# A change to a kernel

A Trainium2 kernel in raw Bass for eight cores. Each change is traced through the code before it is run; then its result is given, and at the end why.

## The inputs

From the reference program:

~~~python
kernel_name = 'mk_seq_postln_d1_jaxref_r8_ed8a14'
~~~

The reference program's inputs, by name, type and shape, before any split over the cores:

~~~text
L0_attn_hidden_states: float32 [2, 1024, 512]
L0_attn_Wq: float32 [4096, 512]
L0_attn_Wk: float32 [1024, 512]
L0_attn_Wv: float32 [1024, 512]
L0_attn_Wo: float32 [512, 4096]
L0_ffn_W_base: float32 [512, 512]
L0_ffn_b_base: float32 [512]
L0_ffn_W_router: float32 [8, 512]
L0_ffn_b_router: float32 [8]
L0_ffn_lora_A: float32 [8, 512, 16]
L0_ffn_lora_B: float32 [8, 16, 512]
~~~

## The kernel

This version passes the check below. Parts that the changes do not touch are left out, as marked.

~~~python
from contextlib import ExitStack
import concourse.bass as bass
from concourse import mybir
from concourse.alu_op_type import AluOpType as ALU
ACT = mybir.ActivationFunctionType
AX = mybir.AxisListType
F32 = mybir.dt.float32
F32R = mybir.dt.float32r
BF16 = mybir.dt.bfloat16
P = 128
N_CORES = 8
EPS = 1e-5
# ... lines 13 to 15 left out
BANK = 512
def attention_ffn(nc, xT, x, wq, wk, wv, wo, b_base, b_router, cosT, sinT, edges, inv_ranks, out):
    I, _, E = x.shape
    G = wo.shape[0]
    C = E // P
    S = cosT.shape[1]
    T = S // P
    D = P
    H = wo.shape[1] * 2
    TV = T - 1
    KEYS = TV * P
    HP = H * P
    BLOCK = 32
    BLOCKS = P // BLOCK
    NEXP = b_router.shape[0]
    R = P
    RANK = R // NEXP
    SCALE = float(D) ** -0.5
    STEPS = G * I
# ... lines 35 to 39 left out
    rope_order = list(start_rope)
    for s in range(STEPS):
        what, n = ("q", s // 2 + 1) if s % 2 == 0 else ("k", s // 2 + 2)
        if n < G:
            rope_order += [(what, n, 0), (what, n, 1)]
    rope_at = {unit: r for r, unit in enumerate(rope_order)}
    def step_rope(s, half):
        if s < 0:
            return None
        return rope_at.get(("q", s // 2 + 1, half) if s % 2 == 0 else ("k", s // 2 + 2, half))
    MOVED_STEPS = range(1, STEPS - 4)
    def has_moved(s):
        return s in MOVED_STEPS
    def moved_until(s):
        return len([j for j in MOVED_STEPS if j < s])
# ... lines 55 to 58 left out
    def is_light(s):
        return step_rope(s, 0) is None
    def step_value(s):
        return s + 4 if s + 4 < 4 * PAIRS else None
    start_splits = [("wk", 0, 0), ("wv", 0, 0), ("wq", 0, 0), ("wq", 0, 1), ("wk", 1, 0), ("wq", 1, 0), ("wq", 1, 1),
                    ("wv", 1, 0)]
    step_splits = []
    for s in range(STEPS):
        n, todo = s // 2, []
        if s == STEPS - 3:
            todo += [("wo", G - 1, 0), ("wo", G - 1, 1)]
# ... lines 70 to 76 stand in the diff
            todo.append(("wv", s // 4 + 2, 0))
        step_splits.append(todo)
    split_order = start_splits + sum(step_splits, [])
    load_at = {w: i for i, w in enumerate(split_order)}
    FIRST_SPLITS = [(("wk", 0, 0), slice(0, 1)), (("wk", 0, 0), slice(1, C)),
# ... lines 82 to 87 stand in the diff
            return ctx.enter_context(nc.sbuf_tensor(name, shape, dt))
        def sem(name):
            return ctx.enter_context(nc.semaphore(name))
        x_hi, x_lo = sb("x_hi", [P, C, S], F32R), sb("x_lo", [P, C, S], F32R)
        y = sb("y", [P, I, E])
        k_hi, k_lo = sb("k_hi", [P, 2, S], F32R), sb("k_lo", [P, 2, S], F32R)
        q_hi, q_lo = sb("q_hi", [P, H, I, P], F32R), sb("q_lo", [P, H, I, P], F32R)
# ... lines 95 to 97 left out
        oT_hi, oT_lo = sb("oT_hi", [P, HP], F32R), sb("oT_lo", [P, HP], F32R)
        wq_hi, wq_lo = sb("wq_hi", [P, C, HP], F32R), sb("wq_lo", [P, C, HP], F32R)
        wk_hi, wk_lo = sb("wk_hi", [P, C, D], F32R), sb("wk_lo", [P, C, D], F32R)
# ... lines 101 to 103 left out
        rope_a, rope_s = sb("rope_a", [P, 2, BANK]), sb("rope_s", [P, 2, BANK])
        cos_sb, sin_sb = sb("cos_sb", [P, S]), sb("sin_sb", [P, S])
        mask = sb("mask", [P, I, KEYS], BF16)
        ident, ident_r = sb("ident", [P, P]), sb("ident_r", [P, P], F32R)
# ... lines 108 to 120 left out
        ps_s = ctx.enter_context(nc.psum_tensor("ps_s", [P, 2, 2 * BANK], F32))
        ps_t = ctx.enter_context(nc.psum_tensor("ps_t", [P, 2, BANK], F32))
        ps_o = ctx.enter_context(nc.psum_tensor("ps_o", [P, BANK], F32))
# ... lines 124 to 131 stand in the diff
        tables_in = [sem("tables_in0"), sem("tables_in1")]
        consts_in, edges_in = sem("consts_in"), sem("edges_in")
        k_chunk_in, v_chunks_in = sem("k_chunk_in"), sem("v_chunks_in")
        cleared, warmed, built = sem("cleared"), sem("warmed"), sem("built")
        xt_in = [sem(f"xt_in{i}") for i in range(len(X_PIECES))]
        y_in = sem("y_in")
        stage_in = [sem("stage_in0"), sem("stage_in1")]
        w_hi_done, w_split = sem("w_hi_done"), sem("w_split")
# ... lines 140 to 147 stand in the diff
        inverted, normed = sem("inverted"), sem("normed")
        pT_ready, pT_hi_done, pT_split = sem("pT_ready"), sem("pT_hi_done"), sem("pT_split")
        blocks_turned, moved, pM_hi_done, pM_split = (sem("blocks_turned"), sem("moved"), sem("pM_hi_done"),
                                                      sem("pM_split"))
        o_ready, oT_hi_done, oT_split = sem("o_ready"), sem("oT_hi_done"), sem("oT_split")
        wo_ready, y_added = sem("wo_ready"), sem("y_added")
        ln1_stats, ln1_mean, ln1_std, ln1_rstd, ln1_shift, ln1_done = (
            sem("ln1_stats"), sem("ln1_mean"), sem("ln1_std"), sem("ln1_rstd"), sem("ln1_shift"), sem("ln1_done"))
        y_turned, y_hi_done, y_split = sem("y_turned"), sem("y_hi_done"), sem("y_split")
        base_summed, end_hi_done, end_split = sem("base_summed"), sem("end_hi_done"), sem("end_split")
# ... lines 158 to 168 left out
        def weight(kind, n, half):
            if kind == "wk":
                return wk_hi[:], wk_lo[:], (C, D)
            if kind == "wv":
                return wv_hi[:], wv_lo[:], (C, 2 * D)
            if kind == "wq":
                cut = slice(half * 2 * D, (half + 1) * 2 * D)
                return wq_hi[:, :, cut], wq_lo[:, :, cut], (C, 2 * D)
            cut = slice(half * 2, half * 2 + 2)
            hi, lo = wo_of(n)
            return hi[:, cut], lo[:, cut], (2, E)
        def split_done(w):
            if w in split_first:
                return first_split, len(split_first) - split_first[::-1].index(w)
            return w_split, split_on_pool.index(w) + 1
        def raw_weights(w):
            a, b = weight(*w)[2]
            return stage[load_at[w] % 2][:, 0:a * b].rearrange("p (a b) -> p a b", a=a)
        def loaded(w):
            return stage_in[load_at[w] % 2], 16 * (load_at[w] // 2 + 1)
        def own(table):
            return table.rearrange("p (t k) -> p t k", k=P)[:, 0:T:T - 1, :]
# ... lines 191 to 193 left out
        def rope_bank(r):
            return startup_bank(r) if r < 6 else ps_m[:]
# ... lines 196 to 214 left out
        def _(sp):
            def load(i):
                kind, n, half = split_order[i]
                src = {"wq": wq, "wk": wk, "wv": wv, "wo": wo}[kind]
                src = src[n, half] if kind in ("wq", "wo") else src[n]
                if i >= 2:
                    sp.wait_ge(*split_done(split_order[i - 2]))
                sp.dma_start(stage[i % 2][:, 0:src.shape[1]], src).then_inc(stage_in[i % 2], 16)
            def load_x(i):
                half, cut = X_PIECES[i][0], slice(*X_PIECES[i][1:])
                sp.dma_start(x_raw[:, half, cut], xT[half][:, cut]).then_inc(xt_in[i], 16)
            def load_tables(half):
                cut = slice(half * BANK, (half + 1) * BANK)
                sp.dma_start(cos_sb[:, cut], cosT[:, cut]).then_inc(tables_in[half], 16)
                sp.dma_start(sin_sb[:, cut], sinT[:, cut]).then_inc(tables_in[half], 16)
            def move(s):
# ... lines 231 to 237 stand in the diff
                        sp.dma_start(p_moved[to, :, rows], p_blocks[rows, :, to]).then_inc(moved, 16)
            sp.dma_start(stage[0][:, 0:D], wk[0][:, 0:D]).then_inc(k_chunk_in, 16)
            load_x(0)
            sp.dma_start(stage[0][:, D:C * D], wk[0][:, D:C * D]).then_inc(stage_in[0], 16)
            for i in range(1, 4):
                load_x(i)
            sp.dma_start(stage[1][:, 0:C * D], wv[0][:, 0:C * D]).then_inc(v_chunks_in, 16)
            sp.dma_start(stage[1][:, C * D:], wv[0][:, C * D:]).then_inc(stage_in[1], 16)
# ... lines 246 to 267 left out
            for i in range(I):
                for a, part in enumerate(PARTS[i]):
                    sp.wait_ge(*((ln2_done, i + 1), (ln2_last, 1))[a])
                    sp.dma_start(out[i][:, part], y[:, i, part]).then_inc(stored, 16)
            sp.wait_ge(stored, 16 * parts_until(I))
        @block.gpsimd
        def _(pool):
# ... lines 275 to 309 stand in the diff
                hi, lo, src = ENDS[j]
                pool.wait_ge(s_ready, (STEPS - I) * H)
                if j == 2:
                    pool.wait_ge(y_added, STEPS - 2)
                else:
                    pool.wait_ge(consts_in, 16 * 3)
                nc.gpsimd.tensor_scalar(hi, src, 1.0, 1.0, ALU.mult, ALU.mult).then_inc(end_hi_done, 1)
                pool.wait_ge(end_hi_done, j + 1)
                nc.gpsimd.tensor_tensor(lo, src, hi.bitcast(F32), ALU.subtract).then_inc(end_split, 1)
            nc.gpsimd.memset(ident[:], 0.0).then_inc(built, 1)
# ... lines 320 to 333 left out
            for i in range(I):
                for e, at in enumerate((0, KEYS - P)):
                    first = (i * 2 + e) * P
                    nc.gpsimd.tensor_scalar(mask[:, i, at:at + P], p[:, 0, 0, first:first + P], 1.0, 1.0,
                                            ALU.mult, ALU.mult).then_inc(built, 1)
            split(*split_order[5])
            for h in range(H):
                norm(0, h)
# ... lines 342 to 360 stand in the diff
        def _(pe):
            def three(out_, a_hi, a_lo, b_hi, b_lo, first, last):
                nc.tensor.matmul(out_, a_hi, b_hi, start=first, stop=False)
                nc.tensor.matmul(out_, a_hi, b_lo, start=False, stop=False)
                return nc.tensor.matmul(out_, a_lo, b_hi, start=False, stop=last)
            def project(r):
                what, n, half = rope_order[r]
                bank = rope_bank(r)
# ... lines 369 to 388 left out
            def project_v(u):
                if u:
                    pe.wait_ge(*split_done(("wv", u // 4, 0)))
                bank = value_bank(u)
# ... lines 393 to 399 left out
                mm.then_inc(v_proj, 1)
            def scores(s, h):
                n, i, u = s // I, s % I, s * H + h
                if h % 2 == 0:
                    pe.wait_ge(qk_split, rope_at[("q", n, h // 2)] + 1)
# ... lines 405 to 411 stand in the diff
                    mm = three(ps_s[:, h % 2, col * P:(col + cnt) * P], q_hi[:, h, i, :], q_lo[:, h, i, :],
                               k_hi[:, n % 2, cut], k_lo[:, n % 2, cut], True, True)
                mm.then_inc(s_ready, 1)
            def turn_p(s, t):
                k = turned_until(s) + t
# ... lines 417 to 423 stand in the diff
                    mm = nc.tensor.transpose(ps_t[:, k % 2, h * P:(h + 1) * P], p[:, s % 2, h, t * P:(t + 1) * P],
                                             ident[:])
                mm.then_inc(pT_ready, 1)
            def times_v(s, t):
                k, j, n = turned_until(s) + t, KEYS_FROM[s % I] + t, s // I
                if t == 0:
                    if s % 4 == 0:
                        pe.wait_ge(v_split, 4 * (s // 4 + 1))
                    if s == STEPS - 1:
                        pe.wait_ge(masked, STEPS * H)
                    elif s:
                        pe.wait_ge(oT_split, s)
                cut = slice(n % 2 * D, (n % 2 + 1) * D)
                v = (slice(None), n // 2 % 2, j, cut)
                of_moved = has_moved(s) and t == TV - 1
                hi, lo = (pM_hi[:], pM_lo[:]) if of_moved else (pT_hi[:, k % 2, :], pT_lo[:, k % 2, :])
                pe.wait_ge(*((pM_hi_done, moved_until(s) + 1) if of_moved else (pT_hi_done, k + 1)))
                nc.tensor.matmul(out_bank(s), v_hi[v], hi, start=t == 0, stop=False)
                nc.tensor.matmul(out_bank(s), v_lo[v], hi, start=False, stop=False)
                pe.wait_ge(*((pM_split, moved_until(s) + 1) if of_moved else (pT_split, k + 1)))
                mm = nc.tensor.matmul(out_bank(s), v_hi[v], lo, start=False, stop=t == TV - 1)
                if t == TV - 1:
# ... lines 446 to 452 stand in the diff
                pe.wait_ge(*split_done(("wo", s // I, 1)))
                w_hi, w_lo = wo_of(s // I)
                for h in range(H):
# ... lines 456 to 533 left out
            project(4)
            scores(0, 0)
            scores(0, 1)
# ... lines 537 to 545 stand in the diff
                more = s + 1 < STEPS
# ... lines 547 to 555 stand in the diff
                    scores(s + 1, 1)
                if more and s and not is_light(s):
                    times_wo(s - 1)
# ... lines 559 to 561 left out
                times_v(s, 0)
                turn_p(s, 2)
                if not more:
# ... lines 565 to 587 stand in the diff
                turn_p(s, 5)
                if s == STEPS - 1:
                    turn_y(0, 0)
# ... lines 591 to 593 left out
                if value is not None:
                    pe.wait_ge(v_split, value + 1)
# ... lines 596 to 612 left out
            base(1, range(C // 2))
            turn_gated(1)
            base(1, range(C // 2, C))
# ... lines 616 to 631 stand in the diff
                src = rope_a[:, r % 2, :]
                if what == "k":
                    if n >= 2:
                        act.wait_ge(s_ready, (n - 1) * I * H)
                    nc.scalar.copy(k_hi[:, n % 2, half * BANK:(half + 1) * BANK], src).then_inc(qk_hi_done, 1)
                else:
                    if n:
                        act.wait_ge(s_ready, (n * I - 1) * H + 2 * half + 2)
                    nc.scalar.copy(q_hi[:, 2 * half:2 * half + 2], src.rearrange("p (h a t) -> p h a t", h=2, a=I))\
                        .then_inc(qk_hi_done, 1)
            def v_high(u):
                pair, j = u // 4, u % 4
                act.wait_ge(v_proj, u + 1)
                if pair >= 2:
                    act.wait_ge(o_ready, 4 * (pair - 1))
                nc.scalar.copy(v_hi[:, pair % 2, 2 * j:2 * j + 2, :], value_bank(u).rearrange("p (t d) -> p t d", t=2))\
                    .then_inc(v_hi_done, 1)
            def exp(s, h):
                act.wait_ge(negated, s * H + h + 1)
                nc.scalar.activation(p[:, s % 2, h, :], p[:, s % 2, h, :], ACT.Exp, bias=neg_max[:, s % 2, h:h + 1],
                                     scale=SCALE, accum_out=row_sum[:, s % 2, h:h + 1]).then_inc(exp_done, 1)
            def p_high(s, t):
                k = turned_until(s) + t
                act.wait_ge(pT_ready, k + 1)
# ... lines 656 to 663 stand in the diff
            def x_high(i):
                half, cut = X_PIECES[i][0], slice(*X_PIECES[i][1:])
                act.wait_ge(xt_in[i], 16)
                nc.scalar.copy(x_hi[:, cut, half * BANK:(half + 1) * BANK], x_raw[:, half, cut]).then_inc(xh_done, 1)
            def weights_high(j):
# ... lines 669 to 674 stand in the diff
                                     scale=rstd[:, 1:2]).then_inc(ln1_last, 1)
            def std_1(i):
                act.wait_ge(ln1_mean, i + 1)
# ... lines 678 to 687 left out
            def y_high(i, a):
                act.wait_ge(y_turned, parts_until(i, a) + 1)
                nc.scalar.copy(x_hi[:, chunks_of(i, a), i * P:(i + 1) * P],
                               turned(i, a).rearrange("p (c t) -> p c t", t=P)).then_inc(y_hi_done, 1)
            def g_high(i):
                act.wait_ge(g_turned, i + 1)
                nc.scalar.copy(q_hi[:, i, 0, :], inner_bank(i)[:, 0:P]).then_inc(g_hi_done, 1)
# ... lines 695 to 697 left out
            for i in range(1, 4):
                x_high(i)
            weights_high(2)
# ... lines 701 to 719 stand in the diff
            qk_high(4)
            v_high(2)
            qk_high(5)
            v_high(3)
# ... lines 724 to 779 stand in the diff
            shifted_1()
            y_high(1, 0)
            y_high(1, 1)
# ... lines 783 to 787 left out
        def _(dve):
            def x_low(i):
                half, cut = X_PIECES[i][0], slice(*X_PIECES[i][1:])
                dst = (slice(None), cut, slice(half * BANK, (half + 1) * BANK))
# ... lines 792 to 794 left out
            def weights_low(j):
                w, cut = FIRST_SPLITS[j]
                hi, lo, _ = weight(*w)
# ... lines 798 to 831 stand in the diff
                dve.wait_ge(rope_sin, r + 1)
                nc.vector.tensor_tensor(rope_a[:, r % 2, :], rope_a[:, r % 2, :], rope_s[:, r % 2, :], ALU.add)\
                    .then_inc(rope_sum, 1)
            def qk_low(r):
                what, n, half = rope_order[r]
                dve.wait_ge(rope_sum, r + 1)
                dve.wait_ge(qk_hi_done, r + 1)
                src = rope_a[:, r % 2, :]
                if what == "k":
                    dst = (slice(None), n % 2, slice(half * BANK, (half + 1) * BANK))
                    nc.vector.tensor_tensor(k_lo[dst], src, k_hi[dst].bitcast(F32), ALU.subtract)\
                        .then_inc(qk_split, 1)
                else:
                    dst = (slice(None), slice(2 * half, 2 * half + 2))
                    nc.vector.tensor_tensor(q_lo[dst], src.rearrange("p (h a t) -> p h a t", h=2, a=I),
                                            q_hi[dst].bitcast(F32), ALU.subtract).then_inc(qk_split, 1)
            def v_low(u):
                pair, j = u // 4, u % 4
                dst = (slice(None), pair % 2, slice(2 * j, 2 * j + 2))
# ... lines 851 to 853 left out
            def mask_max(s, h):
                u, j = s * H + h, s % 2
                dve.wait_ge(s_ready, u + 1)
                nc.vector.tensor_tensor_reduce(p[:, j, h, :], ps_s[:, h % 2, 0:KEYS], mask[:, s % I, :], 1.0, MASKED,
                                               ALU.add, ALU.max, row_max[:, j, h:h + 1]).then_inc(masked, 1)
                dve.wait_ge(masked, u + 1)
                nc.vector.tensor_scalar(neg_max[:, j, h:h + 1], row_max[:, j, h:h + 1], -SCALE, None, ALU.mult)\
                    .then_inc(negated, 1)
            def invert(s, h):
                dve.wait_ge(exp_done, s * H + h + 1)
                nc.vector.reciprocal(row_inv[:, s % 2, h:h + 1], row_sum[:, s % 2, h:h + 1]).then_inc(inverted, 1)
            def p_low(s, t):
                k = turned_until(s) + t
                dve.wait_ge(pT_hi_done, k + 1)
                nc.vector.tensor_tensor(pT_lo[:, k % 2, :], ps_t[:, k % 2, :], pT_hi[:, k % 2, :].bitcast(F32),
# ... lines 869 to 876 stand in the diff
            def add_y(s):
                dve.wait_ge(wo_ready, s + 1)
                if s >= I:
                    dve.wait_ge(y_added, s - 1)
                nc.vector.tensor_tensor(y[:, s % I, :], ps_m[:], y[:, s % I, :], ALU.add).then_inc(y_added, 1)
            def stats_1(i):
                for a in range(len(PARTS[i])):
                    if i == 0:
                        dve.wait_ge(y_added, STEPS - 1)
# ... lines 886 to 962 left out
            qk_low(2)
            rope(3)
            dve.wait_ge(built, BUILT)
# ... lines 966 to 982 stand in the diff
            qk_low(5)
            v_low(3)
            dve.wait_ge(y_in, 16)
# ... lines 986 to 998 stand in the diff
                    mask_max(s + 1, 0)
                p_low(s, 1)
# ... lines 1001 to 1006 stand in the diff
                    invert(s + 1, 1)
# ... lines 1008 to 1061 stand in the diff
            gate(0)
            stats_1(1)
            g_low(0)
            normalise_1(1)
# ... lines 1066 to 1079 left out
def kernel(**inputs):
# ... lines 1081 to 1084 left out
    x, wq, wk, wv, wo = (a["L0_attn_" + k] for k in ("hidden_states", "Wq", "Wk", "Wv", "Wo"))
    B, S, E = x.shape
    D = 128
    G, C, T = wk.shape[0] // D, E // P, S // P
    I = B * S // N_CORES // P
    PER = N_CORES // B
    lora_a = a["L0_ffn_lora_A"]
    NEXP, _, RANK = lora_a.shape
# ... lines 1093 to 1097 left out
    down[NEXP * RANK:NEXP * RANK + NEXP] = a["L0_ffn_W_router"]
    exponent = (np.arange(0, D, 2, dtype=np.float32) / np.float32(D)).astype(np.float32)
    power = np.power(10000.0, exponent.astype(np.float64)).astype(np.float32)
# ... lines 1101 to 1107 stand in the diff
    from_last = np.where(col <= row, np.float32(0), np.float32(MASKED)).astype(np.float32)
    shared = {
        "wq": np.concatenate([laid(wq, G, 2), laid(a["L0_ffn_W_base"], 1, 2)], 0),
# ... lines 1111 to 1117 left out
    for core in range(N_CORES):
        b, quarter = core // PER, core % PER
        first = quarter * I * P
        order = np.roll(np.arange(S), -(first + P))
        xb = x[b]
        ins = {
# ... lines 1124 to 1127 left out
            "cosT": cosT[:, order], "sinT": sinT[:, order],
            "edges": np.concatenate([from_next if quarter < PER - 1 else clear, from_last,
                                     from_next, from_last if quarter > 0 else clear], 1),
# ... lines 1131 to 1137 stand in the diff
    out = np.empty((B, S, E), np.float32)
    for core in range(N_CORES):
        b, first = core // PER, core % PER * I * P
# ... lines 1141 to 1144 left out
~~~

## The check

Each version is built for the chip and then run in the instruction-level simulator with its race detector on. The run must end, and the outputs must be finite and agree with the reference within bounds. A version can fail by a data race, a semaphore race, a deadlock, NaN or inf, wrong values, a read of memory that it has not written, or a refusal by the build. The simulator fills memory that was never written with NaN and refuses most reads of bytes that still belong to an earlier tile. The race detector takes semaphore waits and drains, with what follows from them, as order. Queue order serves between TensorE's matmuls and transposes, except in the row-tile case below; on another engine it does not order a compute instruction's write after an earlier compute instruction's read, whatever the distance. It also counts as data races, when nothing orders them, two engines on one PSUM bank and 32-partition quadrant, reads included; two matmuls from different row tiles of one tiling mode into one bank and quadrant; and two Pool instructions in which different Q7 cores both read or both write the same 16 partitions, the cores being counted from each operand's start partition. A wait on an engine's compute instruction covers its earlier compute instructions. Most reads of SBUF or PSUM bytes last written under another tensor's name are refused, padding included.

## Change 1, to the kernel above

~~~diff
--- before.py
+++ after.py
@@ -70,7 +70,7 @@
         elif s == STEPS - 2:
             todo += [("wq", G, 0), ("wq", G, 1)]
         elif s % 2 == 0:
-            todo += [("wo", n, 0), ("wo", n, 1), ("wk", n + 2, 0)]
+            todo += [("wk", n + 2, 0), ("wo", n, 0), ("wo", n, 1)]
         elif n + 2 < G:
             todo += [("wq", n + 2, 0), ("wq", n + 2, 1)]
         if s % 4 == 3 and s // 4 + 2 <= PAIRS:
@@ -82,6 +82,7 @@
                     (("wv", 0, 0), slice(0, C // 2)), (("wv", 0, 0), slice(C // 2, C))]
     split_first = [w for w, _ in FIRST_SPLITS]
     split_on_pool = [w for w in split_order if w not in split_first]
+    high_on_act = [w for w in sum(step_splits, []) if w[:2] != ("wq", G)]
     ctx = ExitStack()
     with ctx:
         def sb(name, shape, dt=F32):
@@ -124,8 +125,9 @@
         ps_m = ctx.enter_context(nc.psum_tensor("ps_m", [P, BANK], F32))
         p_flat = p[:, :, :, :].rearrange("p a h k -> p (a h k)")
         x_raw = p_flat[:, 2 * H * KEYS - C * S:].rearrange("p (a c t) -> p a c t", a=2, c=C)
-        p_blocks, p_moved = (b[:, 1, :].rearrange("p (h k) -> p h k", h=H) for b in (rope_a, rope_s))
-        pM_hi, pM_lo = oT_hi, oT_lo
+        p_blocks, p_moved = sb("p_blocks", [P, H, P]), sb("p_moved", [P, H, P])
+        pM_hi, pM_lo = sb("pM_hi", [P, HP], F32R), sb("pM_lo", [P, HP], F32R)
+        moved_flat = p_moved[:].rearrange("p h k -> p (h k)")
         gated = rope_a
         rest_hi, rest_lo = k_hi[:, G % 2, 0:E], k_lo[:, G % 2, 0:E]
         bias_hi, bias_lo = k_hi[:, G % 2, E:2 * E], k_lo[:, G % 2, E:2 * E]
@@ -140,8 +142,7 @@
         first_hi_done, first_split = sem("first_hi_done"), sem("first_split")
         xh_done, xl_done = sem("xh_done"), sem("xl_done")
         proj_ready = sem("proj_ready")
-        rope_cos, rope_swapped, rope_sin, rope_sum = (sem("rope_cos"), sem("rope_swapped"), sem("rope_sin"),
-                                                      sem("rope_sum"))
+        rope_cos, rope_sin, rope_sum = sem("rope_cos"), sem("rope_sin"), sem("rope_sum")
         qk_hi_done, qk_split = sem("qk_hi_done"), sem("qk_split")
         v_proj, v_hi_done, v_split = sem("v_proj"), sem("v_hi_done"), sem("v_split")
         s_ready, masked, negated, exp_done = sem("s_ready"), sem("masked"), sem("negated"), sem("exp_done")
@@ -231,7 +232,6 @@
                 sp.wait_ge(blocks_turned, moved_until(s) + 1)
                 if moved_until(s):
                     sp.wait_ge(pM_split, moved_until(s))
-                sp.wait_ge(rope_sum, step_rope(s - 1, 1) + 1)
                 for a in range(BLOCKS):
                     for b in range(BLOCKS):
                         rows, to = slice(a * BLOCK, (a + 1) * BLOCK), slice(b * BLOCK, (b + 1) * BLOCK)
@@ -275,35 +275,50 @@
             def split(kind, n, half):
                 hi, lo, _ = weight(kind, n, half)
                 src = raw_weights((kind, n, half))
-                if kind == "wk" and n:
-                    pool.wait_ge(proj_ready, rope_at[("k", n - 1, 1)] + 1)
-                if kind == "wq" and n:
-                    pool.wait_ge(proj_ready, rope_at[("q", n - 1, half)] + 1)
-                if kind == "wv" and n:
-                    pool.wait_ge(v_proj, 4 * n)
-                if kind == "wo" and n == G - 1:
-                    pool.wait_ge(proj_ready, len(rope_order))
-                elif kind == "wo" and n:
-                    pool.wait_ge(wo_ready, 2 * n)
-                pool.wait_ge(*loaded((kind, n, half)))
-                if kind == "wq" and n == G:
-                    for j in range(2):
-                        diagonal = src[:, 2 * half + j, j * P:(j + 1) * P]
-                        nc.gpsimd.tensor_tensor(diagonal, diagonal, ident[:], ALU.add).then_inc(base_summed, 1)
-                    pool.wait_ge(base_summed, 2 * (half + 1))
-                nc.gpsimd.tensor_scalar(hi, src, 1.0, 1.0, ALU.mult, ALU.mult).then_inc(w_hi_done, 1)
-                pool.wait_ge(w_hi_done, split_done((kind, n, half))[1])
+                if (kind, n, half) in high_on_act:
+                    pool.wait_ge(w_hi_done, split_done((kind, n, half))[1])
+                else:
+                    if kind == "wq" and n:
+                        pool.wait_ge(proj_ready, rope_at[("q", n - 1, half)] + 1)
+                    pool.wait_ge(*loaded((kind, n, half)))
+                    if kind == "wq" and n == G:
+                        pool.wait_ge(base_summed, half + 1)
+                    nc.gpsimd.tensor_scalar(hi, src, 1.0, 1.0, ALU.mult, ALU.mult).then_inc(w_hi_done, 1)
+                    pool.wait_ge(w_hi_done, split_done((kind, n, half))[1])
                 a = lo.shape[1] // 2
                 nc.gpsimd.tensor_tensor(lo[:, :a], src[:, :a], hi[:, :a].bitcast(F32), ALU.subtract)
                 nc.gpsimd.tensor_tensor(lo[:, a:], src[:, a:], hi[:, a:].bitcast(F32), ALU.subtract)\
                     .then_inc(w_split, 1)
+            def add_ident(half):
+                src = raw_weights(("wq", G, half))
+                pool.wait_ge(*loaded(("wq", G, half)))
+                for j in range(2):
+                    diagonal = src[:, 2 * half + j, j * P:(j + 1) * P]
+                    ins = nc.gpsimd.tensor_tensor(diagonal, diagonal, ident[:], ALU.add)
+                ins.then_inc(base_summed, 1)
+            def rotated(r):
+                pool.wait_ge(rope_sin, r + 1)
+                nc.gpsimd.tensor_tensor(rope_a[:, r % 2, :], rope_a[:, r % 2, :], rope_s[:, r % 2, :], ALU.add)\
+                    .then_inc(rope_sum, 1)
+            def qk_low(r):
+                what, n, half = rope_order[r]
+                pool.wait_ge(qk_hi_done, r + 1)
+                src = rope_a[:, r % 2, :]
+                if what == "k":
+                    dst = (slice(None), n % 2, slice(half * BANK, (half + 1) * BANK))
+                    nc.gpsimd.tensor_tensor(k_lo[dst], src, k_hi[dst].bitcast(F32), ALU.subtract)\
+                        .then_inc(qk_split, 1)
+                else:
+                    dst = (slice(None), slice(2 * half, 2 * half + 2))
+                    nc.gpsimd.tensor_tensor(q_lo[dst], src.rearrange("p (h a t) -> p h a t", h=2, a=I),
+                                            q_hi[dst].bitcast(F32), ALU.subtract).then_inc(qk_split, 1)
             def norm(s, h):
                 pool.wait_ge(inverted, s * H + h + 1)
                 nc.gpsimd.tensor_scalar(p[:, s % 2, h, :], p[:, s % 2, h, :], row_inv[:, s % 2, h:h + 1], 1.0,
                                         ALU.mult, ALU.mult).then_inc(normed, 1)
             def moved_low(s):
                 pool.wait_ge(pM_hi_done, moved_until(s) + 1)
-                nc.gpsimd.tensor_tensor(pM_lo[:], rope_s[:, 1, :], pM_hi[:].bitcast(F32), ALU.subtract)\
+                nc.gpsimd.tensor_tensor(pM_lo[:], moved_flat, pM_hi[:].bitcast(F32), ALU.subtract)\
                     .then_inc(pM_split, 1)
             ENDS = ((bias_hi, bias_lo, bb[:]), (br_hi[:], br_lo[:], br[:]), (rest_hi, rest_lo, y[:, 1, :]))
             def split_end(j):
@@ -342,19 +357,40 @@
             split(*split_order[6])
             split(*split_order[7])
             for s in range(STEPS):
+                more = s + 1 < STEPS
+                before, first, second = step_rope(s - 1, 1), step_rope(s, 0), step_rope(s, 1)
+                late = second if step_value(s) is None else None
+                before = None if s and step_value(s - 1) is None else before
                 todo = list(step_splits[s])
-                for h in range(H):
-                    if s + 1 < STEPS:
-                        norm(s + 1, h)
-                    if h == H - 1 and has_moved(s):
-                        moved_low(s)
-                    if h and todo and not is_light(s):
-                        split(*todo.pop(0))
+                if before is not None:
+                    rotated(before)
+                    qk_low(before)
+                if todo and not is_light(s):
+                    split(*todo.pop(0))
+                if more:
+                    norm(s + 1, 0)
+                    norm(s + 1, 1)
+                if todo and not is_light(s):
+                    split(*todo.pop(0))
+                if more:
+                    norm(s + 1, 2)
+                if first is not None:
+                    rotated(first)
+                    qk_low(first)
+                if has_moved(s):
+                    moved_low(s)
+                if more:
+                    norm(s + 1, 3)
+                if late is not None:
+                    rotated(late)
+                    qk_low(late)
                 if s == STEPS - 2:
                     split_end(0)
                     split_end(1)
+                    add_ident(0)
                     split(*todo.pop(0))
                     split_end(2)
+                    add_ident(1)
                 for w in todo:
                     split(*w)
         @block.tensor
@@ -405,7 +441,7 @@
                 if u >= 2:
                     pe.wait_ge(masked, u - 1)
                 else:
-                    pe.wait_ge(rope_cos, 3 + u)
+                    pe.wait_ge(rope_sin, 3 + u)
                     pe.wait_ge(v_split, 1 + u)
                 for col, cnt in ((0, 4), (4, 3)):
                     cut = slice((KEYS_FROM[i] + col) * P, (KEYS_FROM[i] + col + cnt) * P)
@@ -417,7 +453,7 @@
                 if t == 0:
                     pe.wait_ge(normed, (s + 1) * H)
                 if k < 2:
-                    pe.wait_ge(rope_cos, 5 + k)
+                    pe.wait_ge(rope_sin, 5 + k)
                 else:
                     pe.wait_ge(pT_split, k - 1)
                 for h in range(H):
@@ -446,7 +482,7 @@
                     mm.then_inc(o_ready, 1)
             def times_wo(s):
                 if step_rope(s, 1) is not None:
-                    pe.wait_ge(rope_cos, step_rope(s, 1) + 1)
+                    pe.wait_ge(rope_sin, step_rope(s, 1) + 1)
                 else:
                     pe.wait_ge(y_added, s)
                 pe.wait_ge(oT_hi_done, s + 1)
@@ -537,9 +573,9 @@
             project(5)
             scores(0, 2)
             scores(0, 3)
-            pe.wait_ge(rope_cos, 1)
+            pe.wait_ge(rope_sin, 1)
             project_v(2)
-            pe.wait_ge(rope_cos, 2)
+            pe.wait_ge(rope_sin, 2)
             project_v(3)
             pe.wait_ge(built, IDENT_BUILT)
             for s in range(STEPS):
@@ -547,9 +583,8 @@
                 first, value, second = step_rope(s, 0), step_value(s), step_rope(s, 1)
                 if s:
                     times_v(s - 1, TV - 2)
+                    times_v(s - 1, TV - 1)
                 turn_p(s, 0)
-                if s:
-                    times_v(s - 1, TV - 1)
                 turn_p(s, 1)
                 if more:
                     scores(s + 1, 0)
@@ -565,23 +600,23 @@
                     times_wo(s - 1)
                 if more:
                     scores(s + 1, 2)
-                times_v(s, 1)
                 if first is not None and s:
                     pe.wait_ge(y_added, s)
                     project(first)
+                times_v(s, 1)
                 turn_p(s, 3)
                 if more and is_light(s):
                     scores(s + 1, 3)
                 times_v(s, 2)
-                if more and not is_light(s):
-                    scores(s + 1, 3)
                 turn_p(s, 4)
                 if first is not None:
-                    pe.wait_ge(rope_cos, first + 1)
+                    pe.wait_ge(rope_sin, first + 1)
                     if value is not None:
                         project_v(value)
                     else:
                         project(second)
+                if more and not is_light(s):
+                    scores(s + 1, 3)
                 times_v(s, 3)
                 if more and is_light(s):
                     times_wo(s - 1)
@@ -616,16 +651,6 @@
             up(1)
         @block.scalar
         def _(act):
-            def swap(r):
-                act.wait_ge(proj_ready, r + 1)
-                if r >= 2:
-                    act.wait_ge(rope_sum, r - 1)
-                after = (r - len(start_rope)) // 2
-                if r >= len(start_rope) and r % 2 and has_moved(after):
-                    act.wait_ge(pM_split, moved_until(after) + 1)
-                bank = rope_bank(r)
-                nc.scalar.copy(rope_s[0:D // 2, r % 2, :], bank[D // 2:D, :])
-                nc.scalar.copy(rope_s[D // 2:D, r % 2, :], bank[0:D // 2, :]).then_inc(rope_swapped, 1)
             def qk_high(r):
                 what, n, half = rope_order[r]
                 act.wait_ge(rope_sum, r + 1)
@@ -656,8 +681,8 @@
                 nc.scalar.copy(pT_hi[:, k % 2, :], ps_t[:, k % 2, :]).then_inc(pT_hi_done, 1)
             def moved_high(s):
                 act.wait_ge(moved, 16 * BLOCKS * BLOCKS * (moved_until(s) + 1))
-                act.wait_ge(wo_ready, s)
-                nc.scalar.copy(pM_hi[:], rope_s[:, 1, :]).then_inc(pM_hi_done, 1)
+                act.wait_ge(o_ready, s)
+                nc.scalar.copy(pM_hi[:], moved_flat).then_inc(pM_hi_done, 1)
             def o_high(s):
                 act.wait_ge(o_ready, s + 1)
                 nc.scalar.copy(oT_hi[:], out_bank(s)).then_inc(oT_hi_done, 1)
@@ -669,6 +694,20 @@
                 w, cut = FIRST_SPLITS[j]
                 act.wait_ge(*((k_chunk_in, 16), loaded(w), (v_chunks_in, 16), loaded(w))[j])
                 nc.scalar.copy(weight(*w)[0][:, cut], raw_weights(w)[:, cut]).then_inc(first_hi_done, 1)
+            def split_high(kind, n, half):
+                hi, _, _ = weight(kind, n, half)
+                if kind == "wk":
+                    act.wait_ge(proj_ready, rope_at[("k", n - 1, 1)] + 1)
+                elif kind == "wq":
+                    act.wait_ge(proj_ready, rope_at[("q", n - 1, half)] + 1)
+                elif kind == "wv":
+                    act.wait_ge(v_proj, 4 * n)
+                elif n == G - 1:
+                    act.wait_ge(proj_ready, len(rope_order))
+                elif n:
+                    act.wait_ge(wo_ready, 2 * n)
+                act.wait_ge(*loaded((kind, n, half)))
+                nc.scalar.copy(hi, raw_weights((kind, n, half))).then_inc(w_hi_done, 1)
             def shifted_1():
                 act.wait_ge(ln1_shift, 1)
                 nc.scalar.activation(y[:, 1, PARTS[1][1]], first_sum(1, 1), ACT.Identity, bias=shift[:],
@@ -701,19 +740,13 @@
             weights_high(3)
             x_high(4)
             x_high(5)
-            swap(0)
             v_high(0)
             qk_high(0)
             v_high(1)
-            swap(1)
-            swap(2)
             qk_high(1)
-            swap(3)
             qk_high(2)
-            swap(4)
             qk_high(3)
             exp(0, 0)
-            swap(5)
             exp(0, 1)
             exp(0, 2)
             exp(0, 3)
@@ -724,56 +757,58 @@
             for s in range(STEPS):
                 more = s + 1 < STEPS
                 before, first, value, second = step_rope(s - 1, 1), step_rope(s, 0), step_value(s), step_rope(s, 1)
-                if before is not None and step_value(s - 1) is not None:
-                    swap(before)
+                late = second if value is None else None
+                before = None if s and step_value(s - 1) is None else before
+                todo = [w for w in step_splits[s] if w in high_on_act]
                 p_high(s, 0)
                 p_high(s, 1)
                 if s:
                     o_high(s - 1)
+                if todo and not is_light(s):
+                    split_high(*todo.pop(0))
                 if before is not None:
                     qk_high(before)
                 if more:
                     exp(s + 1, 0)
-                if more and s and not is_light(s):
+                if more and not is_light(s):
                     exp(s + 1, 1)
                 p_high(s, 2)
-                if s == 0:
-                    exp(s + 1, 1)
-                    swap(first)
                 if more and is_light(s):
                     exp(s + 1, 1)
-                if first is not None and s:
-                    swap(first)
+                if todo and not is_light(s):
+                    split_high(*todo.pop(0))
                 p_high(s, 3)
-                if more and s and not is_light(s):
-                    exp(s + 1, 2)
-                if s == 0:
+                if more and not is_light(s):
                     exp(s + 1, 2)
                 if s == STEPS - 1:
                     std_1(0)
                 if more and is_light(s):
                     exp(s + 1, 2)
                 p_high(s, 4)
-                if more and s:
+                if first is not None and s:
+                    qk_high(first)
+                if more and is_light(s):
                     exp(s + 1, 3)
                 if s == STEPS - 2:
                     act.wait_ge(exp_done, STEPS * H)
                     nc.scalar.activation(std2[:, 0:1], eps[:], ACT.Sqrt)
                 if value is not None:
                     v_high(value)
-                if first is not None:
+                if s == 0:
                     qk_high(first)
-                if s == 0:
-                    exp(s + 1, 3)
                 p_high(s, 5)
-                if value is None and second is not None:
-                    swap(second)
-                if s == STEPS - 1:
-                    y_high(0, 0)
                 if has_moved(s):
                     moved_high(s)
                 else:
                     p_high(s, 6)
+                if more and not is_light(s):
+                    exp(s + 1, 3)
+                if late is not None:
+                    qk_high(late)
+                for w in todo:
+                    split_high(*w)
+                if s == STEPS - 1:
+                    y_high(0, 0)
             o_high(STEPS - 1)
             g_high(0)
             std_1(1)
@@ -798,34 +833,24 @@
                 dve.wait_ge(first_hi_done, j + 1)
                 nc.vector.tensor_tensor(lo[:, cut], raw_weights(w)[:, cut], hi[:, cut].bitcast(F32), ALU.subtract)\
                     .then_inc(first_split, 1)
-            def times_cos(r):
+            def times_tables(r):
                 what, n, half = rope_order[r]
-                dve.wait_ge(rope_swapped, r + 1)
+                upper, lower = slice(0, D // 2), slice(D // 2, D)
+                dve.wait_ge(proj_ready, r + 1)
                 if r >= 2:
                     dve.wait_ge(qk_split, r - 1)
                 if what == "k":
-                    nc.vector.tensor_tensor(rope_a[:, r % 2, :], rope_bank(r), cos_sb[:, half * BANK:(half + 1) * BANK],
-                                            ALU.mult).then_inc(rope_cos, 1)
+                    to_cos, to_sin, bank = rope_a[:, r % 2, :], rope_s[:, r % 2, :], rope_bank(r)
+                    cos, sin = (table[:, half * BANK:(half + 1) * BANK] for table in (cos_sb, sin_sb))
                 else:
-                    heads = "p (h a t) -> p h a t"
-                    nc.vector.tensor_tensor(rope_a[:, r % 2, :].rearrange(heads, h=2, a=I),
-                                            rope_bank(r).rearrange(heads, h=2, a=I),
-                                            own(cos_sb[:]).unsqueeze(1).broadcast_to([P, 2, I, P]), ALU.mult)\
-                        .then_inc(rope_cos, 1)
-            def times_sin(r):
-                what, n, half = rope_order[r]
-                dve.wait_ge(rope_swapped, r + 1)
-                if what == "k":
-                    s = rope_s[:, r % 2, :]
-                    nc.vector.tensor_tensor(s, s, sin_sb[:, half * BANK:(half + 1) * BANK], ALU.mult)\
-                        .then_inc(rope_sin, 1)
-                else:
-                    s = rope_s[:, r % 2, :].rearrange("p (h a t) -> p h a t", h=2, a=I)
-                    sn = own(sin_sb[:]).unsqueeze(1).broadcast_to([P, 2, I, P])
-                    nc.vector.tensor_tensor(s, s, sn, ALU.mult).then_inc(rope_sin, 1)
+                    to_cos, to_sin, bank = (b.rearrange("p (h a t) -> p h a t", h=2, a=I)
+                                            for b in (rope_a[:, r % 2, :], rope_s[:, r % 2, :], rope_bank(r)))
+                    cos, sin = (own(table[:]).unsqueeze(1).broadcast_to([P, 2, I, P]) for table in (cos_sb, sin_sb))
+                nc.vector.tensor_tensor(to_cos, bank, cos, ALU.mult).then_inc(rope_cos, 1)
+                nc.vector.tensor_tensor(to_sin[upper], bank[lower], sin[lower], ALU.mult)
+                nc.vector.tensor_tensor(to_sin[lower], bank[upper], sin[upper], ALU.mult).then_inc(rope_sin, 1)
             def rope(r):
-                times_cos(r)
-                times_sin(r)
+                times_tables(r)
                 rotated(r)
             def rotated(r):
                 dve.wait_ge(rope_cos, r + 1)
@@ -869,8 +894,8 @@
                                         ALU.subtract).then_inc(pT_split, 1)
             def turn_blocks(s):
                 dve.wait_ge(normed, (s + 1) * H)
-                dve.wait_ge(qk_split, step_rope(s - 1, 1) + 1)
-                nc.vector.transpose(p_blocks, p[:, s % 2, :, KEYS - P:]).then_inc(blocks_turned, 1)
+                dve.wait_ge(moved, 16 * BLOCKS * BLOCKS * moved_until(s))
+                nc.vector.transpose(p_blocks[:], p[:, s % 2, :, KEYS - P:]).then_inc(blocks_turned, 1)
             def o_low(s):
                 dve.wait_ge(oT_hi_done, s + 1)
                 nc.vector.tensor_tensor(oT_lo[:], out_bank(s), oT_hi[:].bitcast(F32), ALU.subtract).then_inc(oT_split, 1)
@@ -966,17 +991,15 @@
             mask_max(0, 0)
             qk_low(3)
             mask_max(0, 1)
-            times_cos(4)
+            times_tables(4)
             invert(0, 0)
             mask_max(0, 2)
             invert(0, 1)
             mask_max(0, 3)
-            times_cos(5)
             invert(0, 2)
-            times_sin(4)
+            rotated(4)
             invert(0, 3)
-            rotated(4)
-            times_sin(5)
+            times_tables(5)
             qk_low(4)
             rotated(5)
             v_low(2)
@@ -986,13 +1009,13 @@
             for s in range(STEPS):
                 more = s + 1 < STEPS
                 before, first, value, second = step_rope(s - 1, 1), step_rope(s, 0), step_value(s), step_rope(s, 1)
-                if before is not None and step_value(s - 1) is not None:
-                    rope(before)
+                late = second if value is None else None
+                before = None if s and step_value(s - 1) is None else before
+                if before is not None:
+                    times_tables(before)
                 p_low(s, 0)
                 if s:
                     o_low(s - 1)
-                if before is not None:
-                    qk_low(before)
                 if has_moved(s):
                     turn_blocks(s)
                 if more:
@@ -1001,6 +1024,8 @@
                 if more:
                     mask_max(s + 1, 1)
                     invert(s + 1, 0)
+                if s == 0:
+                    times_tables(first)
                 if more and s and not is_light(s):
                     add_y(s - 1)
                 if more and s and not is_light(s):
@@ -1008,54 +1033,41 @@
                 p_low(s, 2)
                 if s == 0:
                     invert(s + 1, 1)
-                    times_cos(first)
                 if not more:
                     add_y(s - 1)
                     stats_1(0)
-                if more and s:
+                if more:
                     mask_max(s + 1, 2)
-                    if first is not None:
-                        times_cos(first)
-                    else:
+                    if first is None:
                         invert(s + 1, 1)
+                if first is not None and s:
+                    times_tables(first)
                 p_low(s, 3)
-                if more and s and not is_light(s):
-                    invert(s + 1, 2)
-                if s == 0:
-                    mask_max(s + 1, 2)
-                    times_sin(first)
-                    rotated(first)
+                if more and not is_light(s):
                     invert(s + 1, 2)
                 if s == STEPS - 1:
                     normalise_1(0)
-                if more:
+                if more and is_light(s):
                     mask_max(s + 1, 3)
+                    invert(s + 1, 2)
+                p_low(s, 4)
                 if more and is_light(s):
-                    invert(s + 1, 2)
-                if first is not None and s:
-                    times_sin(first)
-                    rotated(first)
-                p_low(s, 4)
-                if more and s:
                     invert(s + 1, 3)
                 if value is not None:
                     v_low(value)
-                if first is not None:
-                    qk_low(first)
-                if s == 0:
-                    invert(s + 1, 3)
+                if more and not is_light(s):
+                    mask_max(s + 1, 3)
                 if more and is_light(s):
                     add_y(s - 1)
                 p_low(s, 5)
+                if more and not is_light(s):
+                    invert(s + 1, 3)
                 if s == STEPS - 1:
                     y_low(0, 0)
-                if value is None and second is not None:
-                    times_cos(second)
                 if not has_moved(s):
                     p_low(s, 6)
-                if value is None and second is not None:
-                    times_sin(second)
-                    rotated(second)
+                if late is not None:
+                    times_tables(late)
             o_low(STEPS - 1)
             dve.wait_ge(consts_in, 16 * 3)
             sparsemax(0)
@@ -1101,7 +1113,7 @@
     inverse = (np.float32(1.0) / power).astype(np.float32)
     angle = (np.arange(S, dtype=np.float32)[None, :] * inverse[:, None]).astype(np.float64)
     cos, sin = np.cos(angle).astype(np.float32), np.sin(angle).astype(np.float32)
-    cosT, sinT = np.concatenate([cos, cos], 0), np.concatenate([-sin, sin], 0)
+    cosT, sinT = np.concatenate([cos, cos], 0), np.concatenate([sin, -sin], 0)
     row, col = np.arange(P)[:, None], np.arange(P)[None, :]
     clear = np.zeros((P, P), np.float32)
     from_next = np.where(col >= row, np.float32(0), np.float32(MASKED)).astype(np.float32)
@@ -1131,7 +1143,7 @@
             "inv_ranks": np.float32(1) / np.arange(1, NEXP + 1, dtype=np.float32),
         }
         cores.append({k: np.ascontiguousarray(v) for k, v in ins.items()})
-    nc = bacc.Bacc("TRN2", target_bir_lowering=False, num_devices=1)
+    nc = bacc.Bacc("TRN2", target_bir_lowering=False, num_devices=1, dynamic_dma_scratch_size=1024)
     program(nc, cores[0], (I, P, E))
     r = run_bass_kernel_spmd(nc, [{f"in_{k}": v for k, v in ins.items()} for ins in cores],
                              core_ids=list(range(N_CORES)))
~~~

### Trace

1. The hunks, in order.
 - Even steps now list wk before the two wo splits, which changes `split_order`, `load_at` and the stage slots.
 - `high_on_act` names all step splits except wq of G.
 - `p_blocks`, `p_moved`, `pM_hi` and `pM_lo` become tensors of their own. `moved_flat` is added.
 - `rope_swapped` is removed.
 - `move` loses its wait on `rope_sum`.
 - Pool `split` is rewritten: the wk, wv and wo waits leave it, and the high half of `high_on_act` weights moves to ACT. `add_ident`, `rotated` and `qk_low` are added on Pool, and the Pool step loop is reordered.
 - PE waits turn from `rope_cos` to `rope_sin`, and scores, projections and `times_v` are reordered.
 - ACT loses `swap` and gains `split_high`. `moved_high` waits on `o_ready`.
 - DVE gets `times_tables`, and `turn_blocks` waits on `moved`. The step loop is reordered.
 - `sinT` changes sign. The DMA scratch becomes 1024.

2. New tensors. `p_blocks` and `p_moved` take H*P*4 bytes each and the pM pair takes HP*4 each. With H = 4 (four `scores(0, h)` before the steps) this is 8 KiB per partition. The smaller scratch argument moves the other way. The full total cannot be formed from the printed lines, so no sum is made.

3. Rotation operands. `to_sin[upper]` is written from `bank[lower]` (PSUM, partition 64) and `sin[lower]` (SBUF, partition 64), with output at partition 0. There is one PSUM input and one SBUF input, so the two-SBUF-input quadrant hazard of the Trainium skill's VectorE page does not arise. Value: output row d < 64 is bank[64+d] times table row 64+d, which is now -sin. Before, the swapped row d met -sin in table row d. The result is the same, and likewise with +sin for the other half. Closed by `np.concatenate([sin, -sin], 0)`.

4. Who performs `rotated` and `qk_low`? At start DVE runs `rotated(4)`, `qk_low(4)`, `rotated(5)`, `qk_low(5)`, which bring `rope_sum` and `qk_split` to 6. The first Pool one waits `rope_sin` >= 7, whose producer `times_tables(6)` sits on DVE at s = 0. `times_tables(6)` waits `qk_split` >= 5. Can Pool's `qk_split` increment for r = 6 be confused with DVE's for r = 5? `qk_high(6)` on ACT follows `qk_high(5)`, but DVE's `qk_low(5)` precedes `times_tables(6)` in DVE's queue, and a wait on `rope_sin` 7 covers DVE's earlier instructions. Closed by `pool.wait_ge(rope_sin, r + 1)`.

5. The moved path. `turn_blocks(s)` waits `moved` >= 1024 * BLOCKS² / 64 per earlier move; with BLOCKS = 4 that is 256 per move, so the previous DMA reads of `p_blocks` are done. `move` waits `pM_split` for the earlier moved step, which covers both `moved_high` and `moved_low` reads of `p_moved`. `moved_high(s)` waits `o_ready` >= s, so the final `times_v` of s-1 has read pM. (The figure 256 = 16*4*4 is the one that counts; the first expression in this step is superseded.) Closed.

6. Pool `split` for the weights it still does in full. `split_first` holds wk 0 and wv 0. `split_on_pool` therefore starts wq(0,0), wq(0,1), wk(1), wq(1,0), wq(1,1), wv(1), which are indices 2 to 7 of `split_order`. `high_on_act` is built from `step_splits`, so none of these six is in it. They take the else branch:
 `if kind == "wq" and n: pool.wait_ge(proj_ready, ...)`, then `pool.wait_ge(*loaded(...))`, then `nc.gpsimd.tensor_scalar(hi, src, ...)`.
 For wk(1) and wv(1) only `loaded` remains. The old branch had `proj_ready >= rope_at[("k", 0, 1)] + 1` for wk(1) and `v_proj >= 4` for wv(1). Is something else ordering those writes?

7. Take wv(1), the last start split. `weight("wv", n, half)` returns `wv_hi[:], wv_lo[:]` for every n, so wv(1) overwrites wv(0). The PE readers of wv(0) are `project_v(0)` to `project_v(3)`: for u = 2 and 3, `split_done(("wv", u // 4, 0))` is that of wv(0). PE's printed order is `project(5)`, `scores(0, 2)`, `scores(0, 3)`, wait `rope_sin` 1, `project_v(2)`, wait `rope_sin` 2, `project_v(3)`.
 Pool's order is `split(*split_order[5])`, `norm(0, h)` for four heads, `split(*split_order[6])`, `split(*split_order[7])`, with no line between.
 `norm(0, 3)` waits `inverted` >= 4, which follows `exp(0, 3)`, which follows `mask_max(0, 3)`, which waits `s_ready` >= 4. That reaches PE only up to `scores(0, 3)`, just before `project_v(2)`.

8. Other paths to the write. Split 6 is wq(1,1): `proj_ready >= rope_at[("q", 0, 1)] + 1`, one of the six start projections, and `project(5)` itself precedes `scores(0, 2)`. `loaded(wv 1)` is `stage_in[1]` >= 64; `load(7)` waits `split_done(split_order[5])`, which is `w_split` >= 4, an increment of Pool itself. On ACT `v_high(2)`, the first to wait `v_proj` 3, comes after `exp(0, 3)` and `qk_high(4)`. On DVE `invert(0, 3)` precedes `rotated(4)` and `v_low(2)`. So neither carries knowledge of `project_v(2)` or `project_v(3)` into `inverted` 4. Some SP lines around the loads are left out, but the printed `load` has no wait on `v_proj`. The read of `wv_hi`/`wv_lo` by PE and the overwrite by Pool's `tensor_scalar` and `tensor_tensor` stand unordered. If Pool is early, `project_v(3)` would also mix weights of two pairs.

9. wk(1) is the same kind: it overwrites `wk_hi`, read by `project(0)` and `project(1)`, with its wait gone. The Pool lines around that call are left out, so an accidental order there cannot be ruled out. wv(1) does not depend on them.

10. `w_hi_done` now has two incrementers. Pool's wv(1) waits `w_hi_done` >= 6. ACT's first `split_high` is wk(2) at index 8, after `p_high(0, 1)`; it waits `proj_ready` for ("k", 1, 1) and `loaded`, where `load(8)` needs only `w_split` >= 5, from split 6. Nothing makes ACT wait for Pool's sixth high copy, so ACT's increment could meet Pool's wait for 6. This is a second fault, a semaphore one, but its competing increment comes after a further DMA load and Pool's wait stands behind the `tensor_scalar` of step 8. At the end, Pool waits through wo(G-1) before its own wq(G) copies, which closes that boundary.

11. Liveness at the start. At s = 0 ACT's wk(2) needs `load(8)`, freed by split 6; wo(0,0) needs `load(9)`, freed by split 7; wo(0,1) needs `load(10)`, freed by Pool's wk(2) low half, issued before `norm(1, 0)`. No cycle shows here. `add_ident` feeds `base_summed` 1 and 2 ahead of the matching splits.

12. Weighing. The overwrite of `wv_hi` and `wv_lo` by the wv(1) split lacks any order after `project_v(2)` and `project_v(3)` on every schedule, and its `tensor_scalar` precedes the `w_hi_done` ambiguity in Pool's queue. wk(1) probably trips the same detector even sooner. The forecast is a data race in SBUF between PE reads and Pool writes.

Verdict before the run: it fails with a data race (chance of passing: 6 in 100).

### Result

The version failed with a data race.

~~~text
RaceCondition: Single-core race (core 0)
WRITE(wk_hi) without proper synchronization with prior op READ(wk_hi) which is PE instruction #71, but this WRITE is only synchronized with PE instructions through #0.
Prior Instruction I-905 :  PE Matmult out=[dt.float32@ps_o_set:[[512, 128], [1, 512]]] in=[dt.float32r@x_lo_set+512:[[4096, 128], [1, 512]], dt.float32r@wk_hi_set:[[512, 128], [1, 128]]] start_tensor_calc=False stop_tensor_calc=False tile_size=(128, 128) tile_position=(0, 0) 
Current Instruction I-391 :  PL TensorScalarPtr wait:S[stage_in0]>=48 out=[dt.float32r@wk_hi_set:[[512, 128], [1, 512]]] in=[dt.float32@stage0_set:[[1024, 128], [1, 512]], 1, 1] op0=AluOpType.mult reverse0=False op1=AluOpType.mult reverse1=False apply_transpose=False is_tensor_scalar_addr=False is_scalar_tensor_tensor=False is_tensor_tensor_scan=False negate_second_output=False  update:S[w_hi_done]++1
~~~

## Trying a fix

Steps 6, 7, 9 and 10 found this. The message's WRITE(`wk_hi`), I-391, is the high copy of wk(1) on Pool, known to PE only through #0, against PE's read #71. Restore both lost waits, `proj_ready` and `v_proj`; ACT must also wait for `w_hi_done` before adding to it.

~~~diff
--- before.py
+++ after.py
@@ -279,4 +279,8 @@
                     pool.wait_ge(w_hi_done, split_done((kind, n, half))[1])
                 else:
+                    if kind == "wk" and n:
+                        pool.wait_ge(proj_ready, rope_at[("k", n - 1, 1)] + 1)
+                    if kind == "wv" and n:
+                        pool.wait_ge(v_proj, 4 * n)
                     if kind == "wq" and n:
                         pool.wait_ge(proj_ready, rope_at[("q", n - 1, half)] + 1)
@@ -708,4 +712,5 @@
                     act.wait_ge(wo_ready, 2 * n)
                 act.wait_ge(*loaded((kind, n, half)))
+                act.wait_ge(w_hi_done, split_done((kind, n, half))[1] - 1)
                 nc.scalar.copy(hi, raw_weights((kind, n, half))).then_inc(w_hi_done, 1)
             def shifted_1():
~~~

The two Pool waits put wk(1) after both k projections of group 0 and wv(1) after `project_v(3)`. ACT's first high copy then waits for `w_hi_done` 6, so its increment follows all that Pool's wait for 6 counts; later ones follow ACT's own. No cycle shows: `project_v(3)` needs only `rope_sin` 2, and ACT reaches wk(2) after the start. The main risk is another fault in the reordered loops or left-out lines that this race hid. Chance of passing: 77 in 100.

The patched version passed the check.

The run confirms that the three added waits clear the race and build no deadlock; the patched version was not run on a chip. It cures the fault and keeps ACT's high copies, but ACT's first can no longer overtake Pool's sixth. The `w_hi_done` and `v_proj` hunks were not tested alone. "Known to PE only through #0" is reversed: the WRITE is synchronized with PE through #0. "Needs only `rope_sin` 2" is false: `project_v` also waits on `split_done`.

## Why change 1 failed

The deciding rule is in the check and in the message: on an engine other than the reader's, a write into a buffer needs synchronization with the earlier read. Before the change, Pool's `proj_ready` wait for wk and `v_proj` wait for wv protected these lines.

For the count on `w_hi_done`, an increment that a wait does not count must be ordered after that wait or after the increments it counted. Before the change, Pool alone made them.

The Trainium skill's architecture overview says engines run in parallel and unsynced access to the same memory is a real hazard. A chip could thus project k(0) with wk(1) weights, depending on timing (not run).

The trace in hindsight. Steps 6 and 9 reached the reported pair. Steps 7 and 8 put the weight on wv(1), the same omission; the patched version restores its `v_proj` wait, and its race was not run alone.

Step 8 is false in "On DVE `invert(0, 3)` precedes `rotated(4)`": the new order is `invert(0, 2)`, `rotated(4)`, `invert(0, 3)`. `rotated(4)` waits on nothing from `project_v(2)`, so the conclusion stands.

Step 9 left open an accidental order in left-out lines; the result shows none. Its `project(0)` and `project(1)` rest on the unprinted `start_rope`.

Step 10's second fault, two incrementers of `w_hi_done`, was not run alone. The patched version keeps both incrementers and makes ACT wait for the counts below its own first.

To carry over. When a copy into a reused weight buffer moves to another engine for only some of the weights, list each weight that stays behind and check that its write is still ordered after the last reader of the buffer, by a wait of its own branch or by another path.
